# Masked graph attention, sigmoid, residual add and layer normalisation over 16 batches

A Trainium2 kernel in raw Bass, and a series of changes to it. Each change is traced through the code, then its result is given.

The kernel treats 16 batches as pairs `(q, i)` with number `n = 2 * i + q`, and doubles many buffers by the parity `q`. Sync loads `x` and `adj`, spreads the query factors through DRAM and stores the result; the tensor engine transposes, projects and forms each head; ScalarE copies, takes exponentials and `tanh`; VectorE builds weights, adds heads and normalises; gpsimd takes the power for `rstd`. The attention weight of a pair is `max(RD, BD)` times the adjacency, with a column of ones in `G` giving the row sum and `empty_row` marking rows without neighbours. The tensor, scalar and vector engines prepare batch n+1 while they run the heads of batch n, and VectorE finishes batch n-1 at heads 1, 2 and 3. Ordering, within one engine as well as between engines, comes mostly from counting semaphores, whose targets `wait` usually computes from the batch number.

## The reference

~~~python
import numpy as np
import jax
import jax.numpy as jnp
def _softmax(x, axis=-1):
    return jax.nn.softmax(x, axis=axis)
def _gelu(x):
    return jax.nn.gelu(x, approximate=True)
def _silu(x):
    return jax.nn.silu(x)
def _sigmoid(x):
    return jax.nn.sigmoid(x)
def _layernorm(x, axis=-1, eps=1e-05):
    m = jnp.mean(x, axis=axis, keepdims=True)
    v = jnp.var(x, axis=axis, keepdims=True)
    return (x - m) / jnp.sqrt(v + eps)
def _scatter_add(tgt, idx, src, axis=0):
    return tgt.at[idx].add(src)
def _segment_sum(src, seg, n):
    return jax.ops.segment_sum(src, seg, n)
kernel_name = 'mk_adj_resnorm_d1_adj_r2_8eed48'
def setup_inputs(seed: int=0):
    np.random.seed(seed)
    _w = jnp.asarray
    def _rec_inputs():
        import jax
        import jax.numpy as jnp
        _gk = jax.random.key(seed)
        x = -0.0005207 + 1.001 * jax.random.normal(jax.random.fold_in(_gk, 1), (16, 512, 128), jnp.float32)
        _a = jax.random.bernoulli(jax.random.fold_in(_gk, 2), 0.015625, (16, 512, 512))
        _af = _a.astype(jnp.float32)
        adj = _af
        return (x, adj)
    x, adj = _rec_inputs()
    def _L0_gnn_setup():
        import jax, jax.numpy as jnp
        import numpy as np
        DIM = 128
        HEADS = 8
        BS = 8
        N = 512
        NEG = -1000000000.0
        key = jax.random.key(seed)
        ks = jax.random.split(key, 8)
        feats = jax.random.normal(ks[0], (BS, N, DIM), dtype=jnp.float32)
        adj_mat = (jax.random.uniform(ks[1], (BS, N, N)) < 0.1).astype(jnp.float32)
        s = 1.0 / np.sqrt(DIM)
        fc_w = jax.random.normal(ks[2], (DIM, DIM * HEADS), dtype=jnp.float32) * s
        fc_b = jnp.zeros((DIM * HEADS,), dtype=jnp.float32)
        q_w = jax.random.normal(ks[3], (DIM, 1), dtype=jnp.float32) * s
        q_b = jnp.zeros((1,), dtype=jnp.float32)
        k_w = jax.random.normal(ks[4], (DIM, 1), dtype=jnp.float32) * s
        k_b = jnp.zeros((1,), dtype=jnp.float32)
        fp_w = jax.random.normal(ks[5], (DIM * HEADS, DIM), dtype=jnp.float32) * (1.0 / np.sqrt(DIM * HEADS))
        fp_b = jnp.zeros((DIM,), dtype=jnp.float32)
        return {'feats': feats, 'adj_mat': adj_mat, 'fc_w': fc_w, 'fc_b': fc_b, 'q_w': q_w, 'q_b': q_b, 'k_w': k_w, 'k_b': k_b, 'fp_w': fp_w, 'fp_b': fp_b}
    _L0_gnn_all = _L0_gnn_setup()
    _L0_gnn_in = {k: v for k, v in _L0_gnn_all.items() if k in ('fc_w', 'fc_b', 'q_w', 'q_b', 'k_w', 'k_b', 'fp_w', 'fp_b')}
    del _L0_gnn_all
    return {'x': x, 'adj': adj, 'L0_gnn_fc_w': _L0_gnn_in['fc_w'], 'L0_gnn_fc_b': _L0_gnn_in['fc_b'], 'L0_gnn_q_w': _L0_gnn_in['q_w'], 'L0_gnn_q_b': _L0_gnn_in['q_b'], 'L0_gnn_k_w': _L0_gnn_in['k_w'], 'L0_gnn_k_b': _L0_gnn_in['k_b'], 'L0_gnn_fp_w': _L0_gnn_in['fp_w'], 'L0_gnn_fp_b': _L0_gnn_in['fp_b']}
def reference(x, adj, L0_gnn_fc_w, L0_gnn_fc_b, L0_gnn_q_w, L0_gnn_q_b, L0_gnn_k_w, L0_gnn_k_b, L0_gnn_fp_w, L0_gnn_fp_b):
    import jax
    import jax.numpy as jnp
    def _L0_gnn_ref(feats, adj_mat, fc_w, fc_b, q_w, q_b, k_w, k_b, fp_w, fp_b):
        import jax, jax.numpy as jnp
        import numpy as np
        DIM = 128
        HEADS = 8
        BS = 8
        N = 512
        NEG = -1000000000.0
        bs, n, dim = feats.shape
        feat_proj = (feats @ fc_w + fc_b).reshape(bs, n, HEADS, dim).transpose(0, 2, 1, 3)
        q = feat_proj @ q_w + q_b
        k = feat_proj @ k_w + k_b
        logits = q + jnp.swapaxes(k, -1, -2)
        masked = logits + (1.0 - adj_mat[:, None]) * NEG
        masked = jax.nn.leaky_relu(masked, negative_slope=0.01)
        attn = jax.nn.softmax(masked, axis=-1)
        out = attn @ feat_proj
        out = out.transpose(0, 2, 1, 3).reshape(bs, n, HEADS * dim)
        out = out @ fp_w + fp_b + feats
        return jax.nn.sigmoid(out)
    x = _layernorm(x + _L0_gnn_ref(x, adj, L0_gnn_fc_w, L0_gnn_fc_b, L0_gnn_q_w, L0_gnn_q_b, L0_gnn_k_w, L0_gnn_k_b, L0_gnn_fp_w, L0_gnn_fp_b), axis=-1)
    return x
_drawn_inputs = setup_inputs
def setup_inputs(seed=0):
    import zlib
    import numpy as np
    out = dict(_drawn_inputs(seed))
    spreads = {'L0_gnn_fc_b': (0.0, 0.458), 'L0_gnn_fp_b': (0.0, 0.478)}
    factors = {'L0_gnn_q_w': 3.061}
    for name, (base, spread) in spreads.items():
        noise = np.random.default_rng([zlib.crc32(name.encode()), seed]).standard_normal(out[name].shape)
        drawn = base * np.exp(spread * noise) if base else spread * noise
        out[name] = jnp.asarray(drawn.astype(out[name].dtype))
    for name, factor in factors.items():
        out[name] = (out[name] * factor).astype(out[name].dtype)
    return out
~~~

## The kernel

This version passes the check below.

~~~python
from contextlib import ExitStack
import concourse.bass as bass
from concourse import mybir
def graph_attention_resnorm(nc, x, adj, fc_w, fc_b, q_w, q_b, k_w, k_b, fp_w, fp_b, out):
    F32 = mybir.dt.float32
    ALU = mybir.AluOpType
    ACT = mybir.ActivationFunctionType
    AX = mybir.AxisListType
    BATCHES, N, D = x.shape
    H = fc_w.shape[1] // D
    P = 128
    NC = N // P
    HALF = H // 2
    GU = NC * 2
    SLOPE = 0.01
    EPS = 1e-5
    SHIFT = 32.0
    TINY = 1e-30
    ROWS = 48
    K0 = 32
    COLS = D + 1
    NT = 2
    NP = 4
    AHEAD = 2
    assert P == D and H + H <= 16 and BATCHES % 2 == 0
    ctx = ExitStack()
    with ctx:
        def sb(name, shape):
            return ctx.enter_context(nc.sbuf_tensor(name, shape, F32))
        def pb(name, shape):
            return ctx.enter_context(nc.psum_tensor(name, shape, F32))
        def sem(name):
            return ctx.enter_context(nc.semaphore(name))
        W = [sb(f"W{n}", [P, NC, N]) for n in range(NP)]
        ident = sb("ident", [P, P])
        ones = sb("ones", [P, P])
        minus_half = sb("minus_half", [P, NC])
        fcw = sb("fcw", [P, H, D])
        fpw = sb("fpw", [P, H, D])
        qw_bc = sb("qw_bc", [P, D])
        kw_bc = sb("kw_bc", [P, D])
        fcb_rows = sb("fcb_rows", [H, D])
        fcb_cols = sb("fcb_cols", [P, H])
        fpb_row = sb("fpb_row", [1, D])
        qb_col = sb("qb_col", [H, 1])
        kb_col = sb("kb_col", [H, 1])
        qkw = sb("qkw", [H, D])
        row_const = sb("row_const", [H, 4])
        scratch = W[0][:].rearrange("p a b -> p (a b)")[:, 0:H * D].rearrange("p (h d) -> p h d", h=H)
        scratch2 = W[1][:].rearrange("p a b -> p (a b)")[:, 0:H * D].rearrange("p (h d) -> p h d", h=H)
        fcb_spread = sb("fcb_spread", [P, P])
        w_rows = sb("w_rows", [P, ROWS])
        row_scale = sb("row_scale", [ROWS, 1])
        row_negscale = sb("row_negscale", [ROWS, 1])
        row_bias = sb("row_bias", [ROWS, 1])
        V = sb("V", [P, H, D])
        v_sum = sb("v_sum", [P, D])
        out_const = sb("out_const", [P, D])
        x_in = [sb(f"x_in{q}", [P, NC, D]) for q in range(2)]
        adj_in = [sb(f"adj_in{q}", [P, NC, N]) for q in range(2)]
        xT = [sb(f"xT{q}", [P, N]) for q in range(2)]
        adjT = [sb(f"adjT{q}", [P, NC, N]) for q in range(2)]
        R_bc = [sb(f"R_bc{q}", [P, H, N]) for q in range(2)]
        G = [sb(f"G{q}", [P, NC, H, COLS]) for q in range(2)]
        BD = [sb(f"BD{q}", [P, NC, 16]) for q in range(2)]
        x_const = [sb(f"x_const{q}", [P, NC, D]) for q in range(2)]
        x_half = [sb(f"x_half{q}", [P, NC, D]) for q in range(2)]
        mean_out = [sb(f"mean_out{q}", [P, D]) for q in range(2)]
        acc = [sb(f"acc{q}", [P, NC, D]) for q in range(2)]
        result = [sb(f"result{q}", [P, NC, D]) for q in range(2)]
        x_sum = sb("x_sum", [P, 1])
        x_mean_bc = sb("x_mean_bc", [P, P])
        k_max = sb("k_max", [ROWS, 1])
        q_kmax = sb("q_kmax", [H, 1])
        row_exp = sb("row_exp", [P, N])
        R_rows = sb("R_rows", [H, N])
        tanh_z = sb("tanh_z", [P, NC, D])
        y = sb("y", [P, NC, D])
        bn = sb("bn", [P, NC, 6])
        mean_var = sb("mean_var", [P, NC, 2])
        var_eps = sb("var_eps", [P, NC])
        rstd = sb("rstd", [P, NC])
        empty_row = sb("empty_row", [P, NC])
        row_sum = sb("row_sum", [P, NC])
        row_inv = sb("row_inv", [P, NC])
        RD = sb("RD", [P, NT, NC, N])
        R_dram = nc.dram_tensor("R_dram", [2, H, N], F32, kind="Internal").ap()
        ps_head = [pb(f"ps_head{n}", [P, 2, 512]) for n in range(2)]
        ps_proj = [pb(f"ps_proj{n}", [P, 512]) for n in range(2)]
        ps_misc = pb("ps_misc", [P, 512])
        ps_adj = pb("ps_adj", [P, 512])
        def head_out(g, cols):
            v = ps_head[g % 2][:, :, 0:2 * COLS].rearrange("p a (c m) -> p a c m", m=COLS)
            return v[:, :, :, cols]
        s_weights = sem("weights_loaded")
        s_ident = sem("ident_steps")
        s_set = sem("setup_vector_steps")
        s_wt_ps = sem("wT_in_psum")
        s_wt = sem("wT_copied")
        s_v_ps = sem("v_in_psum")
        s_v = sem("v_copied")
        s_cols_ps = sem("fcb_cols_in_psum")
        s_fcb = sem("fcb_spread")
        s_const_ps = sem("out_const_in_psum")
        s_const = sem("out_const_ready")
        s_tables = sem("tables_ready")
        s_x = [sem(f"x_loaded{q}") for q in range(2)]
        s_adj = [sem(f"adj_loaded{q}") for q in range(2)]
        s_rst = sem("R_rows_stored")
        s_rbc = [sem(f"R_broadcast{q}") for q in range(2)]
        s_out = [sem(f"out_stored{q}") for q in range(2)]
        s_xt_ps = sem("xT_in_psum")
        s_xt = sem("xT_ready")
        s_rows_ps = sem("rows_in_psum")
        s_kmax = sem("k_max_steps")
        s_bias = sem("row_bias_ready")
        s_exp = sem("row_exp_ready")
        s_clamp = sem("R_rows_ready")
        s_bd_ps = sem("bd_in_psum")
        s_bd = sem("bd_ready")
        s_adj_ps = sem("adjT_in_psum")
        s_adjt = sem("adjT_ready")
        s_proj_ps = sem("proj_in_psum")
        s_proj = sem("proj_ready")
        s_xmean = sem("x_mean_ready")
        s_mean_ps = sem("mean_out_in_psum")
        s_mean = sem("mean_out_ready")
        s_xres = sem("x_residuals_ready")
        s_rd = sem("rd_tiles_ready")
        s_w = sem("weight_tiles_ready")
        s_head = sem("head_in_psum")
        s_norm = sem("head_added")
        s_sum = sem("row_sum_steps")
        s_z = sem("z_ready")
        s_tanh = sem("tanh_ready")
        s_y = sem("y_steps")
        s_aggr = sem("mean_var_ready")
        s_var = sem("variance_ready")
        s_rstd = sem("rstd_ready")
        s_res = sem("result_ready")
        x_v = x.rearrange("b (c p) d -> b p c d", p=P)
        adj_v = adj.rearrange("b (c p) n -> b p c n", p=P)
        out_v = out.rearrange("b (c p) d -> b p c d", p=P)
        def number(b):
            return b[1] * 2 + b[0]
        def after(b, n=1):
            k = b[0] + n
            return (k % 2, b[1] + k // 2)
        def is_loop(v):
            return not isinstance(v, int)
        def is_batch(b, n):
            return not is_loop(b[1]) and number(b) == n
        def up_to(b, per_batch, n):
            return b[1] * (2 * per_batch) + (b[0] * per_batch + n)
        def wait(eng, s, b, per_batch, n):
            count = up_to(b, per_batch, n)
            if is_loop(count) or count > 0:
                eng.wait_ge(s, count)
        def batches(eng, body):
            body((0, 0))
            with eng.Fori(0, BATCHES // 2 - 1) as i:
                body((1, i))
                body((0, i + 1))
            body((1, BATCHES // 2 - 1))
        block = ctx.enter_context(nc.Block())
        @block.sync
        def _(sp):
            sp.dma_start(x_in[0][:], x_v[0]).then_inc(s_x[0], 16)
            sp.dma_start(fcw[:], fc_w.rearrange("c (h d) -> c h d", h=H)).then_inc(s_weights, 16)
            sp.dma_start(qw_bc[:], q_w.rearrange("d o -> o d").broadcast_to([P, D])).then_inc(s_weights, 16)
            sp.dma_start(kw_bc[:], k_w.rearrange("d o -> o d").broadcast_to([P, D])).then_inc(s_weights, 16)
            sp.dma_start(fcb_rows[:], fc_b.rearrange("(h d) -> h d", h=H)).then_inc(s_weights, 16)
            sp.dma_start(qb_col[:], q_b.rearrange("(a n) -> a n", a=1).broadcast_to([H, 1])).then_inc(s_weights, 16)
            sp.dma_start(kb_col[:], k_b.rearrange("(a n) -> a n", a=1).broadcast_to([H, 1])).then_inc(s_weights, 16)
            sp.dma_start(fpb_row[:], fp_b.rearrange("(a n) -> a n", a=1)).then_inc(s_weights, 16)
            sp.dma_start(fpw[:], fp_w.rearrange("(h d) n -> d h n", h=H)).then_inc(s_weights, 16)
            sp.dma_start(adj_in[0][:], adj_v[0]).then_inc(s_adj[0], 16)
            sp.dma_start(x_in[1][:], x_v[1]).then_inc(s_x[1], 16)
            sp.dma_start(adj_in[1][:], adj_v[1]).then_inc(s_adj[1], 16)
            def spread_R(b):
                q = b[0]
                wait(sp, s_clamp, b, 1, 1)
                sp.dma_start(R_dram[q], R_rows[:]).then_inc(s_rst, 16)
                wait(sp, s_rst, b, 16, 16)
                wait(sp, s_rd, b, H * NC, -H * NC)
                src = R_dram[q].rearrange("(a h) n -> a (h n)", a=1).broadcast_to([P, H * N])
                sp.dma_start(R_bc[q][:].rearrange("p h n -> p (h n)"), src).then_inc(s_rbc[q], 16)
            def load(b):
                q = b[0]
                wait(sp, s_xt, b, 1, -1)
                wait(sp, s_xres, b, 1, -1)
                sp.dma_start(x_in[q][:], x_v[number(b)]).then_inc(s_x[q], 16)
                wait(sp, s_adjt, b, NC, -NC)
                sp.dma_start(adj_in[q][:], adj_v[number(b)]).then_inc(s_adj[q], 16)
            def store(b):
                wait(sp, s_res, b, 1, 1)
                sp.dma_start(out_v[number(b)], result[b[0]][:]).then_inc(s_out[b[0]], 16)
            def body(b):
                if is_loop(b[1]) or number(b) + 2 < BATCHES:
                    load(after(b, 2))
                if not is_batch(b, BATCHES - 1):
                    spread_R(after(b))
                if not is_batch(b, 0):
                    store(after(b, -1))
            spread_R((0, 0))
            body((0, 0))
            with sp.Fori(0, BATCHES // 2 - 2) as i:
                body((1, i))
                body((0, i + 1))
            for n in range(BATCHES - 3, BATCHES):
                body((n % 2, n // 2))
            store((1, BATCHES // 2 - 1))
            for q in range(2):
                sp.wait_ge(s_out[q], 16 * (BATCHES // 2))
        @block.gpsimd
        def _(pool):
            pool.memset(ident[:], 0.0).then_inc(s_ident, 1)
            pool.memset(minus_half[:], -0.5).then_inc(s_ident, 1)
            pool.wait_ge(s_ident, 2)
            pool.affine_select(out=ident[:], in_=ident[:], compare_op=ALU.not_equal, fill=1.0, base=0,
                               pattern=[[-1, P]], channel_multiplier=1).then_inc(s_ident, 1)
            def body(b):
                wait(pool, s_var, b, 1, 1)
                wait(pool, s_res, b, 1, 0)
                if is_loop(b[1]) or b[1] > 0:
                    pool.wait_ge(s_out[b[0]], b[1] * 16)
                pool.tensor_tensor(rstd[:], var_eps[:], minus_half[:], ALU.pow).then_inc(s_rstd, 1)
            body((0, 0))
            body((1, 0))
            with pool.Fori(0, BATCHES // 2 - 1) as i:
                body((0, i + 1))
                body((1, i + 1))
        @block.scalar
        def _(act):
            for n in range(2):
                act.wait_ge(s_wt_ps, n + 1)
                act.activation(scratch[:, HALF * n:HALF * (n + 1), :],
                               ps_proj[n][:].rearrange("p (h d) -> p h d", h=HALF), ACT.Copy).then_inc(s_wt, 1)
            for n in range(2):
                act.wait_ge(s_v_ps, n + 1)
                act.activation(V[:, HALF * n:HALF * (n + 1), :],
                               ps_head[n][:, 0, :].rearrange("p (h d) -> p h d", h=HALF),
                               ACT.Copy).then_inc(s_v, 1)
            def xt_copy(b):
                wait(act, s_xt_ps, b, 1, 1)
                wait(act, s_xmean, b, 1, 0)
                act.activation(xT[b[0]][:], ps_misc[:], ACT.Copy, accum_out=x_sum[:]).then_inc(s_xt, 1)
            def adj_copy(b, jc):
                wait(act, s_adj_ps, b, NC, jc + 1)
                act.activation(adjT[b[0]][:, jc, :], ps_adj[:], ACT.Copy).then_inc(s_adjt, 1)
            def rows_exp(b):
                wait(act, s_bias, b, 1, 1)
                wait(act, s_clamp, b, 1, 0)
                wait(act, s_bd_ps, b, 1, 0)
                act.activation(row_exp[0:ROWS, :], ps_misc[0:ROWS, :], ACT.Exp, bias=row_bias[:],
                               scale=row_scale[:]).then_inc(s_exp, 1)
            def proj_copy(b, u):
                wait(act, s_proj_ps, b, GU, u + 1)
                jc, half = u // 2, u % 2
                act.activation(G[b[0]][:, jc, HALF * half:HALF * (half + 1), 0:D],
                               ps_proj[u % 2][:].rearrange("p (h d) -> p h d", h=HALF),
                               ACT.Copy).then_inc(s_proj, 1)
            def mean_copy(b):
                wait(act, s_mean_ps, b, 1, 1)
                act.activation(mean_out[b[0]][:], ps_misc[:, 0:D], ACT.Copy).then_inc(s_mean, 1)
            def rd_tiles(b, h):
                q = b[0]
                if h == 0:
                    act.wait_ge(s_rbc[q], b[1] * 16 + 16)
                    wait(act, s_bd, b, 1, 1)
                for jc in range(NC):
                    wait(act, s_w, b, H * NC, (h - NT) * NC + jc + 1)
                    act.activation(RD[:, h % NT, jc, :], R_bc[q][:, h, :], ACT.Copy,
                                   scale=BD[q][:, jc, H + h:H + h + 1]).then_inc(s_rd, 1)
            def tanh(b):
                wait(act, s_z, b, 1, 1)
                act.activation(tanh_z[:], acc[b[0]][:], ACT.Tanh, scale=0.5).then_inc(s_tanh, 1)
            def prepare(b, slot):
                if slot == 1:
                    adj_copy(b, 0)
                    rows_exp(b)
                if slot == 2:
                    adj_copy(b, 1)
                    proj_copy(b, 0)
                if slot == 3:
                    proj_copy(b, 1)
                    proj_copy(b, 2)
                if slot == 4:
                    proj_copy(b, 3)
                    proj_copy(b, 4)
                    adj_copy(b, 2)
                if slot == 5:
                    proj_copy(b, 5)
                    proj_copy(b, 6)
                    adj_copy(b, 3)
                if slot == 6:
                    proj_copy(b, 7)
                    mean_copy(b)
            def body(b):
                final = is_batch(b, BATCHES - 1)
                for h in range(H):
                    if h == 0 and not final:
                        xt_copy(after(b))
                    if h + AHEAD < H:
                        rd_tiles(b, h + AHEAD)
                    elif not final:
                        rd_tiles(after(b), h + AHEAD - H)
                    if h == 0 and not is_batch(b, 0):
                        tanh(after(b, -1))
                    if not final:
                        prepare(after(b), h)
            xt_copy((0, 0))
            for slot in range(H):
                prepare((0, 0), slot)
            for h in range(AHEAD):
                rd_tiles((0, 0), h)
            batches(act, body)
            tanh((1, BATCHES // 2 - 1))
        @block.tensor
        def _(pe):
            pe.wait_ge(s_weights, 8 * 16)
            pe.wait_ge(s_ident, 3)
            for n in range(2):
                for k in range(HALF):
                    t = pe.transpose(ps_proj[n][:, k * D:(k + 1) * D], fcw[:, HALF * n + k, :], ident[:])
                t.then_inc(s_wt_ps, 1)
            pe.transpose(ps_misc[:, 0:H], fcb_rows[:], ident[0:H, 0:H]).then_inc(s_cols_ps, 1)
            for n in range(2):
                pe.wait_ge(s_wt, n + 1)
                for k in range(HALF):
                    h = HALF * n + k
                    m = pe.matmul(ps_head[n][:, 0, k * D:(k + 1) * D], scratch[:, h, :], fpw[:, h, :],
                                  start=True, stop=True)
                m.then_inc(s_v_ps, 1)
            for h in range(H):
                pe.wait_ge(s_fcb, h + 1)
                pe.matmul(ps_adj[:, 0:D], x_mean_bc[:] if h % 2 else fcb_spread[:], fpw[:, h, :],
                          start=h == 0, stop=False).then_inc(s_const_ps, 1)
            pe.wait_ge(s_tables, 1)
            pe.matmul(ps_adj[:, 0:D], ones[0:1, :], fpb_row[:], start=False, stop=True).then_inc(s_const_ps, 1)
            pe.wait_ge(s_const, 1)
            pe.wait_ge(s_v, 2)
            def xt(b):
                q = b[0]
                pe.wait_ge(s_x[q], b[1] * 16 + 16)
                wait(pe, s_mean, b, 1, 0)
                for c in range(NC):
                    t = pe.transpose(ps_misc[:, c * P:(c + 1) * P], x_in[q][:, c, :], ident[:])
                t.then_inc(s_xt_ps, 1)
            def rows(b):
                wait(pe, s_xt, b, 1, 1)
                pe.matmul(ps_misc[0:ROWS, :], w_rows[:], xT[b[0]][:], start=True, stop=True).then_inc(s_rows_ps, 1)
            def adj_t(b, jc):
                q = b[0]
                if jc == 0:
                    pe.wait_ge(s_adj[q], b[1] * 16 + 16)
                wait(pe, s_adjt, b, NC, jc)
                for ic in range(NC):
                    t = pe.transpose(ps_adj[:, ic * P:(ic + 1) * P], adj_in[q][:, ic, jc * P:(jc + 1) * P], ident[:])
                t.then_inc(s_adj_ps, 1)
            def bd(b):
                wait(pe, s_exp, b, 1, 1)
                for c in range(NC):
                    t = pe.transpose(ps_misc[:, c * P:(c + 1) * P], row_exp[:, c * P:(c + 1) * P], ident[:])
                t.then_inc(s_bd_ps, 1)
            def proj(b, u):
                jc, half = u // 2, u % 2
                wait(pe, s_proj, b, GU, u - 1)
                pe.matmul(ps_proj[u % 2][:], xT[b[0]][:, jc * P:(jc + 1) * P],
                          V[:, HALF * half:HALF * (half + 1), :], start=True, stop=True).then_inc(s_proj_ps, 1)
            def mean(b):
                wait(pe, s_xmean, b, 1, 1)
                wait(pe, s_bd, b, 1, 1)
                pe.matmul(ps_misc[:, 0:D], x_mean_bc[:], v_sum[:], start=True, stop=True).then_inc(s_mean_ps, 1)
            def prepare(b, slot):
                if slot == 0:
                    rows(b)
                    adj_t(b, 0)
                if slot == 1:
                    adj_t(b, 1)
                    proj(b, 0)
                if slot == 2:
                    bd(b)
                    proj(b, 1)
                    proj(b, 2)
                if slot == 3:
                    proj(b, 3)
                    proj(b, 4)
                    adj_t(b, 2)
                if slot == 4:
                    proj(b, 5)
                    proj(b, 6)
                    adj_t(b, 3)
                if slot == 5:
                    proj(b, 7)
                    mean(b)
            def head(b, h):
                if h == 0:
                    wait(pe, s_proj, b, GU, GU)
                wait(pe, s_norm, b, H, h - 1)
                for ic in range(NC):
                    for jc in range(NC):
                        if ic == 0:
                            wait(pe, s_w, b, H * NC, h * NC + jc + 1)
                        o = (ic % 2) * COLS
                        m = pe.matmul(ps_head[h % 2][:, ic // 2, o:o + COLS],
                                      W[h % NP][:, jc, ic * P:(ic + 1) * P], G[b[0]][:, jc, h, :],
                                      start=jc == 0, stop=jc == NC - 1)
                m.then_inc(s_head, 1)
            def body(b):
                final = is_batch(b, BATCHES - 1)
                if not final:
                    xt(after(b))
                for h in range(H):
                    head(b, h)
                    if not final:
                        prepare(after(b), h)
            xt((0, 0))
            for slot in range(H):
                prepare((0, 0), slot)
            batches(pe, body)
        @block.vector
        def _(dve):
            steps = [0]
            def step(ins):
                steps[0] += 1
                ins.then_inc(s_set, 1)
                dve.wait_ge(s_set, steps[0])
            step(dve.memset(ones[:], 1.0))
            step(dve.memset(w_rows[:], 0.0))
            step(dve.memset(row_bias[:], 0.0))
            step(dve.memset(row_exp[:], 0.0))
            step(dve.memset(row_scale[:], 0.0))
            for q in range(2):
                step(dve.memset(G[q][:, :, :, D:D + 1], 1.0))
            step(dve.memset(row_scale[0:H, :], SLOPE - 1.0))
            step(dve.memset(row_scale[K0:K0 + 2 * H, :], SLOPE))
            step(dve.memset(row_scale[K0:K0 + H, :], 1.0))
            step(dve.tensor_scalar(row_negscale[:], row_scale[:], -1.0, None, ALU.mult))
            dve.wait_ge(s_weights, 8 * 16)
            step(dve.tensor_tensor(scratch2[:], fcw[:], qw_bc[:].unsqueeze(1).broadcast_to([P, H, D]), ALU.mult))
            step(dve.tensor_reduce(w_rows[:, 0:H], scratch2[:], AX.X, ALU.add))
            step(dve.tensor_tensor(scratch2[:], fcw[:], kw_bc[:].unsqueeze(1).broadcast_to([P, H, D]), ALU.mult))
            step(dve.tensor_reduce(w_rows[:, K0:K0 + H], scratch2[:], AX.X, ALU.add))
            step(dve.tensor_copy(w_rows[:, K0 + H:K0 + 2 * H], w_rows[:, K0:K0 + H]))
            step(dve.tensor_tensor(qkw[:], qw_bc[0:H, :], kw_bc[0:H, :], ALU.add))
            step(dve.tensor_tensor(qkw[:], qkw[:], fcb_rows[:], ALU.mult))
            step(dve.tensor_reduce(row_const[:, 0:1], qkw[:], AX.X, ALU.add))
            step(dve.tensor_tensor(row_const[:, 1:2], row_const[:, 0:1], qb_col[:], ALU.add))
            step(dve.tensor_tensor(row_const[:, 2:3], row_const[:, 1:2], kb_col[:], ALU.add))
            step(dve.tensor_scalar(row_const[:, 3:4], row_const[:, 2:3], SLOPE - 1.0, None, ALU.mult))
            dve.wait_ge(s_cols_ps, 1)
            step(dve.tensor_copy(fcb_cols[:], ps_misc[:, 0:H]))
            for h in range(H):
                if h >= 2:
                    dve.wait_ge(s_const_ps, h - 1)
                dst = x_mean_bc if h % 2 else fcb_spread
                dve.tensor_scalar(dst[:], ones[:], fcb_cols[:, h:h + 1], None, ALU.mult).then_inc(s_fcb, 1)
            dve.wait_ge(s_v, 2)
            step(dve.tensor_reduce(v_sum[:], V[:].rearrange("p h d -> p d h"), AX.X, ALU.add))
            dve.nop().then_inc(s_tables, 1)
            dve.wait_ge(s_const_ps, H + 1)
            dve.tensor_copy(out_const[:], ps_adj[:, 0:D]).then_inc(s_const, 1)
            dve.wait_ge(s_const, 1)
            def row_bias_of(b):
                wait(dve, s_mean_ps, b, 1, 0)
                wait(dve, s_xt, b, 1, 1)
                dve.tensor_scalar(x_mean_bc[:], ones[:], x_sum[:], 1.0 / N, ALU.mult, ALU.mult).then_inc(s_xmean, 1)
                wait(dve, s_rows_ps, b, 1, 1)
                wait(dve, s_exp, b, 1, 0)
                dve.tensor_reduce(k_max[K0:K0 + 2 * H, :], ps_misc[K0:K0 + 2 * H, :], AX.X,
                                  ALU.max).then_inc(s_kmax, 1)
                wait(dve, s_kmax, b, 2, 1)
                dve.tensor_scalar(row_bias[K0:K0 + 2 * H, :], k_max[K0:K0 + 2 * H, :],
                                  row_negscale[K0:K0 + 2 * H, :], SHIFT, ALU.mult, ALU.add)
                dve.tensor_copy(q_kmax[:], k_max[K0:K0 + H, :]).then_inc(s_kmax, 1)
                wait(dve, s_kmax, b, 2, 2)
                dve.tensor_scalar(row_bias[0:H, :], q_kmax[:], SLOPE - 1.0, row_const[:, 3:4],
                                  ALU.mult, ALU.add).then_inc(s_bias, 1)
            def clamp(b):
                wait(dve, s_exp, b, 1, 1)
                wait(dve, s_rst, b, 16, 0)
                dve.tensor_scalar(R_rows[:], row_exp[0:H, :], 1.0, None, ALU.min).then_inc(s_clamp, 1)
            def bd_copy(b):
                wait(dve, s_bd_ps, b, 1, 1)
                wait(dve, s_rd, b, H * NC, -H * NC)
                dve.tensor_copy(BD[b[0]][:],
                                ps_misc[:].rearrange("p (c r) -> p c r", r=P)[:, :, K0:K0 + 2 * H]
                                ).then_inc(s_bd, 1)
            def residuals(b):
                q = b[0]
                dve.wait_ge(s_x[q], b[1] * 16 + 16)
                dve.tensor_tensor(x_const[q][:], x_in[q][:], out_const[:].unsqueeze(1).broadcast_to([P, NC, D]),
                                  ALU.add)
                dve.tensor_scalar(x_half[q][:], x_in[q][:], 0.5, None, ALU.add).then_inc(s_xres, 1)
            def weights(b, h):
                q = b[0]
                wait(dve, s_head, b, H, h - NP + 1)
                for jc in range(NC):
                    if h == 0:
                        wait(dve, s_adjt, b, NC, jc + 1)
                    wait(dve, s_rd, b, H * NC, h * NC + jc + 1)
                    if h == 0 and jc == 0:
                        wait(dve, s_bd, b, 1, 1)
                    dve.scalar_tensor_tensor(out=W[h % NP][:, jc, :], in0=RD[:, h % NT, jc, :],
                                             scalar=BD[q][:, jc, h:h + 1], in1=adjT[q][:, jc, :],
                                             op0=ALU.max, op1=ALU.mult).then_inc(s_w, 1)
            def add_head(b, h):
                q = b[0]
                wait(dve, s_head, b, H, h + 1)
                wait(dve, s_sum, b, 2 * H, 2 * h)
                sums = head_out(h, slice(D, D + 1))
                dst = row_sum[:].rearrange("p (a c m) -> p a c m", a=2, m=1)
                if h == 0:
                    wait(dve, s_z, b, 1, 0)
                    dve.tensor_scalar(empty_row[:].rearrange("p (a c m) -> p a c m", a=2, m=1), sums, 0.0, None,
                                      ALU.is_equal)
                dve.tensor_scalar(dst, sums, TINY, None, ALU.max).then_inc(s_sum, 1)
                wait(dve, s_sum, b, 2 * H, 2 * h + 1)
                dve.reciprocal(row_inv[:], row_sum[:]).then_inc(s_sum, 1)
                wait(dve, s_sum, b, 2 * H, 2 * h + 2)
                if h == 0:
                    wait(dve, s_xres, b, 1, 1)
                else:
                    wait(dve, s_norm, b, H, h)
                for ic in range(NC):
                    v = head_out(h, slice(0, D))[:, ic // 2, ic % 2, :]
                    base = x_const[q] if h == 0 else acc[q]
                    n = dve.scalar_tensor_tensor(out=acc[q][:, ic, :], in0=v, scalar=row_inv[:, ic:ic + 1],
                                                 in1=base[:, ic, :], op0=ALU.mult, op1=ALU.add)
                if h == H - 1:
                    n.then_inc(s_norm, 1)
                    wait(dve, s_norm, b, H, H)
                    wait(dve, s_mean, b, 1, 1)
                    for ic in range(NC):
                        n = dve.scalar_tensor_tensor(out=acc[q][:, ic, :], in0=mean_out[q][:],
                                                     scalar=empty_row[:, ic:ic + 1], in1=acc[q][:, ic, :],
                                                     op0=ALU.mult, op1=ALU.add)
                    n.then_inc(s_z, 1)
                else:
                    n.then_inc(s_norm, 1)
            def statistics(b):
                q = b[0]
                wait(dve, s_tanh, b, 1, 1)
                dve.scalar_tensor_tensor(out=y[:], in0=tanh_z[:], scalar=0.5, in1=x_half[q][:], op0=ALU.mult,
                                         op1=ALU.add).then_inc(s_y, 1)
                wait(dve, s_y, b, 2, 1)
                for ic in range(NC):
                    n = dve.bn_stats(bn[:, ic, :], y[:, ic, :])
                n.then_inc(s_y, 1)
            def variance(b):
                for ic in range(NC):
                    n = dve.bn_aggr(mean_var[:, ic, :], bn[:, ic, :])
                n.then_inc(s_aggr, 1)
                wait(dve, s_aggr, b, 1, 1)
                dve.tensor_scalar(var_eps[:], mean_var[:, :, 1], EPS, None, ALU.add).then_inc(s_var, 1)
            def normalize(b):
                q = b[0]
                wait(dve, s_rstd, b, 1, 1)
                for ic in range(NC):
                    n = dve.tensor_scalar(result[q][:, ic, :], y[:, ic, :], mean_var[:, ic, 0:1],
                                          rstd[:, ic:ic + 1], ALU.subtract, ALU.mult)
                n.then_inc(s_res, 1)
            def prepare(b, slot):
                if slot == 1:
                    row_bias_of(b)
                if slot == 2:
                    clamp(b)
                if slot == 3:
                    bd_copy(b)
                if slot == 5:
                    residuals(b)
            def body(b):
                final = is_batch(b, BATCHES - 1)
                for h in range(H):
                    if not final:
                        prepare(after(b), h)
                    if h == 2 and not is_batch(b, 0):
                        wait(dve, s_y, after(b, -1), 2, 2)
                    if h + AHEAD < H:
                        weights(b, h + AHEAD)
                    elif not final:
                        weights(after(b), h + AHEAD - H)
                    add_head(b, h)
                    if not is_batch(b, 0):
                        if h == 1:
                            statistics(after(b, -1))
                        if h == 2:
                            variance(after(b, -1))
                        if h == 3:
                            normalize(after(b, -1))
            for slot in range(H):
                prepare((0, 0), slot)
            for h in range(AHEAD):
                weights((0, 0), h)
            batches(dve, body)
            last = (1, BATCHES // 2 - 1)
            statistics(last)
            wait(dve, s_y, last, 2, 2)
            variance(last)
            normalize(last)
_INS = ["x", "adj", "L0_gnn_fc_w", "L0_gnn_fc_b", "L0_gnn_q_w", "L0_gnn_q_b", "L0_gnn_k_w", "L0_gnn_k_b",
        "L0_gnn_fp_w", "L0_gnn_fp_b"]
def kernel(**inputs):
    import numpy as np
    import concourse.bacc as bacc
    from concourse.bass_utils import run_bass_kernel_spmd
    nc = bacc.Bacc("TRN2", target_bir_lowering=False, num_devices=1)
    arrays, args = {}, []
    for name in _INS:
        a = np.ascontiguousarray(inputs[name])
        arrays[f"in_{name}"] = a
        args.append(nc.dram_tensor(f"in_{name}", a.shape, mybir.dt.from_np(a.dtype), kind="ExternalInput").ap())
    shape = inputs["x"].shape
    args.append(nc.dram_tensor("out", shape, mybir.dt.from_np(np.dtype("float32")), kind="ExternalOutput").ap())
    graph_attention_resnorm(nc, *args)
    r = run_bass_kernel_spmd(nc, [arrays], core_ids=[0])
    return r.results[0]["out"]
~~~

## The check

Each version is built for the chip and then run in the instruction-level simulator with its race detector on. The run must end, and the outputs must be finite and agree with the reference within bounds. A version can fail by a data race (a PSUM bank conflict among them), a semaphore race, a deadlock, NaN or inf, wrong values, a read of memory that it has not written, or a refusal by the build. The simulator fills memory that was never written with NaN and refuses most reads of bytes that still belong to an earlier tile.

## Change 1, to the kernel above

~~~diff
--- before.py
+++ after.py
@@ -512,7 +512,6 @@
                 sums = head_out(h, slice(D, D + 1))
                 dst = row_sum[:].rearrange("p (a c m) -> p a c m", a=2, m=1)
                 if h == 0:
-                    wait(dve, s_z, b, 1, 0)
                     dve.tensor_scalar(empty_row[:].rearrange("p (a c m) -> p a c m", a=2, m=1), sums, 0.0, None,
                                       ALU.is_equal)
                 dve.tensor_scalar(dst, sums, TINY, None, ALU.max).then_inc(s_sum, 1)
@@ -521,6 +520,7 @@
                 wait(dve, s_sum, b, 2 * H, 2 * h + 2)
                 if h == 0:
                     wait(dve, s_xres, b, 1, 1)
+                    wait(dve, s_tanh, b, 1, -1)
                 else:
                     wait(dve, s_norm, b, H, h)
                 for ic in range(NC):
~~~

The change drops the `s_z` wait before `add_head` writes `empty_row` for a new batch, and adds an `s_tanh` wait before the first head writes `acc`. Two things are to be checked: whether the previous batch's reads of `empty_row` come before its rewrite, and whether `tanh` has finished reading `acc[q]` two batches back before `add_head` overwrites it.

`empty_row` is read by the four closing `scalar_tensor_tensor` instructions of head 7, and the last of them raises `s_z`. For batch 1 VectorE then issues the four instructions of `weights(b, 2)` and enters `add_head(b, 0)`. The waits on that path are `s_head` at 7, `s_rd` at 41 to 44, `s_head` at 9 and `s_sum` at 16.

`s_sum` 16 comes from the `reciprocal` of batch 0's head 7, before the reads. `s_head` 9 needs `s_norm` 7 and `s_w` 36, also raised before them. `s_rd` 41 to 44 comes from `rd_tiles`, which ScalarE issues ahead of the `tanh` that waits on `s_z`. So the `is_equal` write is not ordered after the four reads. The chip's FIFO queue, with four instructions in between, would take the reads first, but the race detector needs a wait.

For `acc[q]`, the new wait names n-1, reached by `tanh` of batch n-2, and `statistics` of n-2 already waited for it. That holds, but it stands after the `empty_row` write and concerns an older batch. The write is a data race.

Verdict: it fails with a data race.

Result: the version failed with a data race.

~~~text
RaceCondition: Single-core race (core 0)
WRITE(empty_row) without proper synchronization with prior op READ(empty_row) which is DVE instruction #141, but this WRITE is only synchronized with DVE instructions through #140.
Prior Instruction I-2271 : DVE TensorScalarPtr wait:S[mean_out_ready]>=1 out=[dt.float32@acc0_set:[[512, 128], [1, 128]]] in=[dt.float32@mean_out0_set:[[128, 128], [1, 128]], dt.float32@empty_row_set:[[4, 128], [1, 1]], dt.float32@acc0_set:[[512, 128], [1, 128]]] op0=AluOpType.mult reverse0=False op1=AluOpType.add reverse1=False apply_transpose=False is_tensor_scalar_addr=False is_scalar_tensor_tensor=True is_tensor_tensor_scan=False negate_second_output=False 
[cut]
~~~

## Change 2, to the kernel above

~~~diff
--- before.py
+++ after.py
@@ -146,22 +146,20 @@
         def after(b, n=1):
             k = b[0] + n
             return (k % 2, b[1] + k // 2)
-        def is_loop(v):
-            return not isinstance(v, int)
         def is_batch(b, n):
-            return not is_loop(b[1]) and number(b) == n
+            return isinstance(b[1], int) and number(b) == n
         def up_to(b, per_batch, n):
             return b[1] * (2 * per_batch) + (b[0] * per_batch + n)
         def wait(eng, s, b, per_batch, n):
             count = up_to(b, per_batch, n)
-            if is_loop(count) or count > 0:
+            if not isinstance(count, int) or count > 0:
                 eng.wait_ge(s, count)
-        def batches(eng, body):
-            body((0, 0))
+        def batches(eng, first, body, last, body_end=None):
+            first((0, 0))
             with eng.Fori(0, BATCHES // 2 - 1) as i:
                 body((1, i))
                 body((0, i + 1))
-            body((1, BATCHES // 2 - 1))
+            last((1, BATCHES // 2 - 1))
         block = ctx.enter_context(nc.Block())
         @block.sync
         def _(sp):
@@ -196,7 +194,7 @@
                 wait(sp, s_res, b, 1, 1)
                 sp.dma_start(out_v[number(b)], result[b[0]][:]).then_inc(s_out[b[0]], 16)
             def body(b):
-                if is_loop(b[1]) or number(b) + 2 < BATCHES:
+                if not (isinstance(b[1], int) and number(b) + 2 >= BATCHES):
                     load(after(b, 2))
                 if not is_batch(b, BATCHES - 1):
                     spread_R(after(b))
@@ -222,14 +220,8 @@
             def body(b):
                 wait(pool, s_var, b, 1, 1)
                 wait(pool, s_res, b, 1, 0)
-                if is_loop(b[1]) or b[1] > 0:
-                    pool.wait_ge(s_out[b[0]], b[1] * 16)
                 pool.tensor_tensor(rstd[:], var_eps[:], minus_half[:], ALU.pow).then_inc(s_rstd, 1)
-            body((0, 0))
-            body((1, 0))
-            with pool.Fori(0, BATCHES // 2 - 1) as i:
-                body((0, i + 1))
-                body((1, i + 1))
+            batches(pool, body, body, body)
         @block.scalar
         def _(act):
             for n in range(2):
@@ -274,6 +266,7 @@
                                    scale=BD[q][:, jc, H + h:H + h + 1]).then_inc(s_rd, 1)
             def tanh(b):
                 wait(act, s_z, b, 1, 1)
+                wait(act, s_y, b, 2, 0)
                 act.activation(tanh_z[:], acc[b[0]][:], ACT.Tanh, scale=0.5).then_inc(s_tanh, 1)
             def prepare(b, slot):
                 if slot == 1:
@@ -314,7 +307,7 @@
                 prepare((0, 0), slot)
             for h in range(AHEAD):
                 rd_tiles((0, 0), h)
-            batches(act, body)
+            batches(act, body, body, body)
             tanh((1, BATCHES // 2 - 1))
         @block.tensor
         def _(pe):
@@ -418,7 +411,7 @@
             xt((0, 0))
             for slot in range(H):
                 prepare((0, 0), slot)
-            batches(pe, body)
+            batches(pe, body, body, body)
         @block.vector
         def _(dve):
             steps = [0]
@@ -512,7 +505,6 @@
                 sums = head_out(h, slice(D, D + 1))
                 dst = row_sum[:].rearrange("p (a c m) -> p a c m", a=2, m=1)
                 if h == 0:
-                    wait(dve, s_z, b, 1, 0)
                     dve.tensor_scalar(empty_row[:].rearrange("p (a c m) -> p a c m", a=2, m=1), sums, 0.0, None,
                                       ALU.is_equal)
                 dve.tensor_scalar(dst, sums, TINY, None, ALU.max).then_inc(s_sum, 1)
@@ -521,6 +513,7 @@
                 wait(dve, s_sum, b, 2 * H, 2 * h + 2)
                 if h == 0:
                     wait(dve, s_xres, b, 1, 1)
+                    wait(dve, s_tanh, b, 1, -1)
                 else:
                     wait(dve, s_norm, b, H, h)
                 for ic in range(NC):
@@ -542,6 +535,7 @@
             def statistics(b):
                 q = b[0]
                 wait(dve, s_tanh, b, 1, 1)
+                wait(dve, s_res, b, 1, 0)
                 dve.scalar_tensor_tensor(out=y[:], in0=tanh_z[:], scalar=0.5, in1=x_half[q][:], op0=ALU.mult,
                                          op1=ALU.add).then_inc(s_y, 1)
                 wait(dve, s_y, b, 2, 1)
@@ -553,10 +547,13 @@
                     n = dve.bn_aggr(mean_var[:, ic, :], bn[:, ic, :])
                 n.then_inc(s_aggr, 1)
                 wait(dve, s_aggr, b, 1, 1)
+                wait(dve, s_rstd, b, 1, 0)
                 dve.tensor_scalar(var_eps[:], mean_var[:, :, 1], EPS, None, ALU.add).then_inc(s_var, 1)
             def normalize(b):
                 q = b[0]
                 wait(dve, s_rstd, b, 1, 1)
+                if not (isinstance(b[1], int) and b[1] == 0):
+                    dve.wait_ge(s_out[q], b[1] * 16)
                 for ic in range(NC):
                     n = dve.tensor_scalar(result[q][:, ic, :], y[:, ic, :], mean_var[:, ic, 0:1],
                                           rstd[:, ic:ic + 1], ALU.subtract, ALU.mult)
@@ -593,7 +590,7 @@
                 prepare((0, 0), slot)
             for h in range(AHEAD):
                 weights((0, 0), h)
-            batches(dve, body)
+            batches(dve, body, body, body)
             last = (1, BATCHES // 2 - 1)
             statistics(last)
             wait(dve, s_y, last, 2, 2)
~~~

The change moves the `s_out` wait from the gpsimd body to `normalize`, routes gpsimd through `batches`, adds waits around `tanh`, `statistics` and `variance`, and drops the `s_z` wait. Two things are to be checked: whether each `result[q]` is stored before `normalize` rewrites it, and whether the previous batch's reads of `empty_row` come before `add_head` rewrites it.

`store` adds 16 to `s_out[q]` per batch of parity `q`, so the batches before `(q, i)` bring it to 16·i. `normalize` waits `dve.wait_ge(s_out[q], b[1] * 16)` ahead of its four writes, which covers the store of `(q, i - 1)`. The first place holds.

`empty_row` is read by the last four `scalar_tensor_tensor` instructions of head 7, which end by raising `s_z`. In batch 1 VectorE then waits for `s_head` 7, `s_rd` 41 to 44, `s_head` 9 and `s_sum` 16 before the `is_equal` write. `s_sum` 16 and the `s_norm` 7 and `s_w` 36 behind `s_head` 9 are raised before the reads. `rd_tiles` raises `s_rd` ahead of the `tanh` that waits for `s_z`.

The added vector waits stand behind that write: `s_tanh` later in head 0, the others at heads 1 to 3. The write can therefore pass the reads as the race detector counts order, though the chip's FIFO queue, with four `weights` instructions in between, would read first. It is a data race.

Verdict: it fails with a data race.

Result: the version failed with a data race.

~~~text
RaceCondition: Single-core race (core 0)
WRITE(empty_row) without proper synchronization with prior op READ(empty_row) which is DVE instruction #141, but this WRITE is only synchronized with DVE instructions through #140.
Prior Instruction I-2279 : DVE TensorScalarPtr wait:S[mean_out_ready]>=1 out=[dt.float32@acc0_set:[[512, 128], [1, 128]]] in=[dt.float32@mean_out0_set:[[128, 128], [1, 128]], dt.float32@empty_row_set:[[4, 128], [1, 1]], dt.float32@acc0_set:[[512, 128], [1, 128]]] op0=AluOpType.mult reverse0=False op1=AluOpType.add reverse1=False apply_transpose=False is_tensor_scalar_addr=False is_scalar_tensor_tensor=True is_tensor_tensor_scan=False negate_second_output=False 
[cut]
~~~

## Change 3, to the kernel above

~~~diff
--- before.py
+++ after.py
@@ -154,14 +154,14 @@
             return b[1] * (2 * per_batch) + (b[0] * per_batch + n)
         def wait(eng, s, b, per_batch, n):
             count = up_to(b, per_batch, n)
-            if is_loop(count) or count > 0:
+            if not isinstance(count, int) or count > 0:
                 eng.wait_ge(s, count)
-        def batches(eng, body):
-            body((0, 0))
+        def batches(eng, first, body, last, body_end=None):
+            first((0, 0))
             with eng.Fori(0, BATCHES // 2 - 1) as i:
                 body((1, i))
                 body((0, i + 1))
-            body((1, BATCHES // 2 - 1))
+            last((1, BATCHES // 2 - 1))
         block = ctx.enter_context(nc.Block())
         @block.sync
         def _(sp):
@@ -196,7 +196,7 @@
                 wait(sp, s_res, b, 1, 1)
                 sp.dma_start(out_v[number(b)], result[b[0]][:]).then_inc(s_out[b[0]], 16)
             def body(b):
-                if is_loop(b[1]) or number(b) + 2 < BATCHES:
+                if not (isinstance(b[1], int) and number(b) + 2 >= BATCHES):
                     load(after(b, 2))
                 if not is_batch(b, BATCHES - 1):
                     spread_R(after(b))
@@ -222,14 +222,8 @@
             def body(b):
                 wait(pool, s_var, b, 1, 1)
                 wait(pool, s_res, b, 1, 0)
-                if is_loop(b[1]) or b[1] > 0:
-                    pool.wait_ge(s_out[b[0]], b[1] * 16)
                 pool.tensor_tensor(rstd[:], var_eps[:], minus_half[:], ALU.pow).then_inc(s_rstd, 1)
-            body((0, 0))
-            body((1, 0))
-            with pool.Fori(0, BATCHES // 2 - 1) as i:
-                body((0, i + 1))
-                body((1, i + 1))
+            batches(pool, body, body, body)
         @block.scalar
         def _(act):
             for n in range(2):
@@ -274,6 +268,7 @@
                                    scale=BD[q][:, jc, H + h:H + h + 1]).then_inc(s_rd, 1)
             def tanh(b):
                 wait(act, s_z, b, 1, 1)
+                wait(act, s_y, b, 2, 0)
                 act.activation(tanh_z[:], acc[b[0]][:], ACT.Tanh, scale=0.5).then_inc(s_tanh, 1)
             def prepare(b, slot):
                 if slot == 1:
@@ -314,7 +309,7 @@
                 prepare((0, 0), slot)
             for h in range(AHEAD):
                 rd_tiles((0, 0), h)
-            batches(act, body)
+            batches(act, body, body, body)
             tanh((1, BATCHES // 2 - 1))
         @block.tensor
         def _(pe):
@@ -418,7 +413,7 @@
             xt((0, 0))
             for slot in range(H):
                 prepare((0, 0), slot)
-            batches(pe, body)
+            batches(pe, body, body, body)
         @block.vector
         def _(dve):
             steps = [0]
@@ -521,6 +516,7 @@
                 wait(dve, s_sum, b, 2 * H, 2 * h + 2)
                 if h == 0:
                     wait(dve, s_xres, b, 1, 1)
+                    wait(dve, s_tanh, b, 1, -1)
                 else:
                     wait(dve, s_norm, b, H, h)
                 for ic in range(NC):
@@ -542,6 +538,7 @@
             def statistics(b):
                 q = b[0]
                 wait(dve, s_tanh, b, 1, 1)
+                wait(dve, s_res, b, 1, 0)
                 dve.scalar_tensor_tensor(out=y[:], in0=tanh_z[:], scalar=0.5, in1=x_half[q][:], op0=ALU.mult,
                                          op1=ALU.add).then_inc(s_y, 1)
                 wait(dve, s_y, b, 2, 1)
@@ -553,10 +550,13 @@
                     n = dve.bn_aggr(mean_var[:, ic, :], bn[:, ic, :])
                 n.then_inc(s_aggr, 1)
                 wait(dve, s_aggr, b, 1, 1)
+                wait(dve, s_rstd, b, 1, 0)
                 dve.tensor_scalar(var_eps[:], mean_var[:, :, 1], EPS, None, ALU.add).then_inc(s_var, 1)
             def normalize(b):
                 q = b[0]
                 wait(dve, s_rstd, b, 1, 1)
+                if not (isinstance(b[1], int) and b[1] == 0):
+                    dve.wait_ge(s_out[q], b[1] * 16)
                 for ic in range(NC):
                     n = dve.tensor_scalar(result[q][:, ic, :], y[:, ic, :], mean_var[:, ic, 0:1],
                                           rstd[:, ic:ic + 1], ALU.subtract, ALU.mult)
@@ -593,7 +593,7 @@
                 prepare((0, 0), slot)
             for h in range(AHEAD):
                 weights((0, 0), h)
-            batches(dve, body)
+            batches(dve, body, body, body)
             last = (1, BATCHES // 2 - 1)
             statistics(last)
             wait(dve, s_y, last, 2, 2)
~~~

The change moves the `s_out` wait from the gpsimd body to `normalize`, routes gpsimd through `batches`, and adds waits in `tanh`, `add_head`, `statistics` and `variance`. Two things are to be checked: whether the `s_out[q]` count in `normalize` covers the store of the previous contents of `result[q]`, and whether every added wait names a count reachable without a cycle between engines.

Each `store` adds 16 to `s_out[q]`, and batch `(q, i)` is preceded by i batches of its parity. `normalize` waits for `b[1] * 16` directly before its four writes to `result[q]`, so the store of `(q, i - 1)`, the previous contents, has landed in full. At i = 0 nothing was stored and the count is 0. The first place holds.

For batch n, `tanh`, `statistics`, `variance` and `normalize` run in body n+1, or after the loop for batch 15. `s_y` at 2n comes from `statistics` of n-1 at head 1 of body n, which waits for the earlier `tanh` of n-1 and for `s_res` n-1, raised in body n-1. `s_tanh` at n-1 comes from `tanh` of n-2. `s_res` at n comes from `normalize` of n-1 in body n. `s_rstd` at n comes from gpsimd, after `s_var` n and `s_res` n-1.

The store of n-2 sits in sync's body n-1 behind `load` of n+1 and `spread_R` of n, whose `s_xres` n and `s_clamp` n+1 VectorE raises in bodies n-2 and n-1. Gpsimd still runs 1 + 14 + 1 = 16 bodies. Every added wait points to earlier work, so no circle closes.

Verdict: it passes the check.

Result: the version passed the check.

## Change 4, on top of change 3

~~~diff
--- before.py
+++ after.py
@@ -146,10 +146,8 @@
         def after(b, n=1):
             k = b[0] + n
             return (k % 2, b[1] + k // 2)
-        def is_loop(v):
-            return not isinstance(v, int)
         def is_batch(b, n):
-            return not is_loop(b[1]) and number(b) == n
+            return isinstance(b[1], int) and number(b) == n
         def up_to(b, per_batch, n):
             return b[1] * (2 * per_batch) + (b[0] * per_batch + n)
         def wait(eng, s, b, per_batch, n):
@@ -421,23 +419,23 @@
                 steps[0] += 1
                 ins.then_inc(s_set, 1)
                 dve.wait_ge(s_set, steps[0])
-            step(dve.memset(ones[:], 1.0))
-            step(dve.memset(w_rows[:], 0.0))
-            step(dve.memset(row_bias[:], 0.0))
-            step(dve.memset(row_exp[:], 0.0))
-            step(dve.memset(row_scale[:], 0.0))
+            dve.memset(ones[:], 1.0)
+            dve.memset(w_rows[:], 0.0)
+            dve.memset(row_bias[:], 0.0)
+            dve.memset(row_exp[:], 0.0)
+            dve.memset(row_scale[:], 0.0)
             for q in range(2):
-                step(dve.memset(G[q][:, :, :, D:D + 1], 1.0))
+                dve.memset(G[q][:, :, :, D:D + 1], 1.0)
             step(dve.memset(row_scale[0:H, :], SLOPE - 1.0))
             step(dve.memset(row_scale[K0:K0 + 2 * H, :], SLOPE))
             step(dve.memset(row_scale[K0:K0 + H, :], 1.0))
-            step(dve.tensor_scalar(row_negscale[:], row_scale[:], -1.0, None, ALU.mult))
+            dve.tensor_scalar(row_negscale[:], row_scale[:], -1.0, None, ALU.mult)
             dve.wait_ge(s_weights, 8 * 16)
             step(dve.tensor_tensor(scratch2[:], fcw[:], qw_bc[:].unsqueeze(1).broadcast_to([P, H, D]), ALU.mult))
             step(dve.tensor_reduce(w_rows[:, 0:H], scratch2[:], AX.X, ALU.add))
             step(dve.tensor_tensor(scratch2[:], fcw[:], kw_bc[:].unsqueeze(1).broadcast_to([P, H, D]), ALU.mult))
             step(dve.tensor_reduce(w_rows[:, K0:K0 + H], scratch2[:], AX.X, ALU.add))
-            step(dve.tensor_copy(w_rows[:, K0 + H:K0 + 2 * H], w_rows[:, K0:K0 + H]))
+            dve.tensor_copy(w_rows[:, K0 + H:K0 + 2 * H], w_rows[:, K0:K0 + H])
             step(dve.tensor_tensor(qkw[:], qw_bc[0:H, :], kw_bc[0:H, :], ALU.add))
             step(dve.tensor_tensor(qkw[:], qkw[:], fcb_rows[:], ALU.mult))
             step(dve.tensor_reduce(row_const[:, 0:1], qkw[:], AX.X, ALU.add))
@@ -507,7 +505,6 @@
                 sums = head_out(h, slice(D, D + 1))
                 dst = row_sum[:].rearrange("p (a c m) -> p a c m", a=2, m=1)
                 if h == 0:
-                    wait(dve, s_z, b, 1, 0)
                     dve.tensor_scalar(empty_row[:].rearrange("p (a c m) -> p a c m", a=2, m=1), sums, 0.0, None,
                                       ALU.is_equal)
                 dve.tensor_scalar(dst, sums, TINY, None, ALU.max).then_inc(s_sum, 1)
@@ -546,6 +543,8 @@
                     n = dve.bn_stats(bn[:, ic, :], y[:, ic, :])
                 n.then_inc(s_y, 1)
             def variance(b):
+                dve.wait_ge(s_tables, 1)
+                wait(dve, s_y, b, 2, 2)
                 for ic in range(NC):
                     n = dve.bn_aggr(mean_var[:, ic, :], bn[:, ic, :])
                 n.then_inc(s_aggr, 1)
@@ -575,8 +574,6 @@
                 for h in range(H):
                     if not final:
                         prepare(after(b), h)
-                    if h == 2 and not is_batch(b, 0):
-                        wait(dve, s_y, after(b, -1), 2, 2)
                     if h + AHEAD < H:
                         weights(b, h + AHEAD)
                     elif not final:
@@ -596,7 +593,6 @@
             batches(dve, body, body, body)
             last = (1, BATCHES // 2 - 1)
             statistics(last)
-            wait(dve, s_y, last, 2, 2)
             variance(last)
             normalize(last)
 _INS = ["x", "adj", "L0_gnn_fc_w", "L0_gnn_fc_b", "L0_gnn_q_w", "L0_gnn_q_b", "L0_gnn_k_w", "L0_gnn_k_b",
~~~

The change removes the per-instruction wait from several setup instructions, drops the `s_z` wait in `add_head`, and moves the `s_y` wait into `variance`. Two things are to be checked: whether the setup writes to `row_scale`, `w_rows` and `row_exp` stay ordered before overlapping writes and later readers, and whether the previous batch's reads of `empty_row` come before its rewrite.

`dve.memset(row_scale[:], 0.0)` writes all 48 rows and now raises no semaphore; two memsets of `G` follow. Next comes `step(dve.memset(row_scale[0:H, :], SLOPE - 1.0))`, which writes rows 0 to 7 again. Its `step` waits for `s_set` at 1 only after issuing it, and it is the first stepped instruction. VectorE has thus passed no wait before this second write, and the two writes to rows 0 to 7 have no semaphore order. On the chip the FIFO queue would take them in order; the race detector requires the wait.

`w_rows` is better placed: the three stepped memsets stand between its memset and `tensor_reduce` into `w_rows[:, 0:H]`. `row_exp` is next written by ScalarE behind `s_bias`, far later.

`empty_row` holds a second fault. Batch 1 rewrites it after `s_head` 9 and `s_sum` 16, neither of which follows batch 0's four closing reads. That write comes in the loop over batches, whereas `row_scale` is overwritten in the setup, so the data race on `row_scale` is met first.

Verdict: it fails with a data race.

Result: the version failed with a data race.

~~~text
RaceCondition: Single-core race (core 0)
WRITE(row_scale) without proper synchronization with prior op WRITE(row_scale) which is DVE instruction #5, but this WRITE is only synchronized with DVE instructions through #0.
Prior Instruction I-1993 : DVE Memset out=[dt.float32@row_scale_set:[[1, 48], [1, 1]]] mode=Const constant=0 
Current Instruction I-1996 : DVE Memset out=[dt.float32@row_scale_set:[[1, 8], [1, 1]]] mode=Const constant=3212669092  update:S[setup_vector_steps]++1
~~~

## Change 5, on top of change 3

~~~diff
--- before.py
+++ after.py
@@ -146,10 +146,8 @@
         def after(b, n=1):
             k = b[0] + n
             return (k % 2, b[1] + k // 2)
-        def is_loop(v):
-            return not isinstance(v, int)
         def is_batch(b, n):
-            return not is_loop(b[1]) and number(b) == n
+            return isinstance(b[1], int) and number(b) == n
         def up_to(b, per_batch, n):
             return b[1] * (2 * per_batch) + (b[0] * per_batch + n)
         def wait(eng, s, b, per_batch, n):
@@ -516,7 +514,6 @@
                 wait(dve, s_sum, b, 2 * H, 2 * h + 2)
                 if h == 0:
                     wait(dve, s_xres, b, 1, 1)
-                    wait(dve, s_tanh, b, 1, -1)
                 else:
                     wait(dve, s_norm, b, H, h)
                 for ic in range(NC):
@@ -538,7 +535,6 @@
             def statistics(b):
                 q = b[0]
                 wait(dve, s_tanh, b, 1, 1)
-                wait(dve, s_res, b, 1, 0)
                 dve.scalar_tensor_tensor(out=y[:], in0=tanh_z[:], scalar=0.5, in1=x_half[q][:], op0=ALU.mult,
                                          op1=ALU.add).then_inc(s_y, 1)
                 wait(dve, s_y, b, 2, 1)
~~~

The change inlines `is_loop` into `is_batch` and removes the `s_tanh` wait in `add_head` and the `s_res` wait in `statistics`. Two things are to be checked: whether `tanh` has read `acc[q]` before the first head two batches later overwrites it, and whether `normalize` has read `y` before the next batch's `statistics` rewrites it.

`tanh` of batch n-2 reads `acc[q]` and raises `s_tanh` to n-1. `statistics` of n-2, at head 1 of VectorE's body n-1, starts with `wait(dve, s_tanh, b, 1, 1)`, which names that same n-1. The first head of batch n, which overwrites `acc[q]`, is issued by VectorE in body n, after that wait. The first place holds.

`normalize` of n-1 reads `y` at head 3 of body n. At head 7 of the same body VectorE issues the four closing `scalar_tensor_tensor` instructions, the last raising `s_z` to n+1. `tanh` of n waits for n+1, and `statistics` of n waits for the `s_tanh` n+1 that it raises. The Trainium skill, "PSUM — Partial Sum Buffer", states that the vector queue is strictly FIFO, and four heads with their own `s_sum` waits separate `normalize` from the `s_z` increment. So the reads of `y` are over.

The final `statistics` takes the same path through `s_z` 16 and `s_tanh` 16. `is_batch` keeps its meaning, since `is_loop` was the negated `isinstance`. Both buffers stay ordered.

Verdict: it passes the check.

Result: the version passed the check.

## Change 6, on top of change 5

~~~diff
--- before.py
+++ after.py
@@ -435,7 +435,7 @@
             step(dve.tensor_reduce(w_rows[:, 0:H], scratch2[:], AX.X, ALU.add))
             step(dve.tensor_tensor(scratch2[:], fcw[:], kw_bc[:].unsqueeze(1).broadcast_to([P, H, D]), ALU.mult))
             step(dve.tensor_reduce(w_rows[:, K0:K0 + H], scratch2[:], AX.X, ALU.add))
-            step(dve.tensor_copy(w_rows[:, K0 + H:K0 + 2 * H], w_rows[:, K0:K0 + H]))
+            dve.tensor_copy(w_rows[:, K0 + H:K0 + 2 * H], w_rows[:, K0:K0 + H])
             step(dve.tensor_tensor(qkw[:], qw_bc[0:H, :], kw_bc[0:H, :], ALU.add))
             step(dve.tensor_tensor(qkw[:], qkw[:], fcb_rows[:], ALU.mult))
             step(dve.tensor_reduce(row_const[:, 0:1], qkw[:], AX.X, ALU.add))
@@ -478,7 +478,7 @@
                 wait(dve, s_bd_ps, b, 1, 1)
                 wait(dve, s_rd, b, H * NC, -H * NC)
                 dve.tensor_copy(BD[b[0]][:],
-                                ps_misc[:].rearrange("p (c r) -> p c r", r=P)[:, :, K0:K0 + 2 * H]
+                                ps_misc[:, 0:NC * ROWS].rearrange("p (c r) -> p c r", r=ROWS)[:, :, K0:K0 + 2 * H]
                                 ).then_inc(s_bd, 1)
             def residuals(b):
                 q = b[0]
@@ -514,6 +514,7 @@
                 wait(dve, s_sum, b, 2 * H, 2 * h + 2)
                 if h == 0:
                     wait(dve, s_xres, b, 1, 1)
+                    wait(dve, s_tanh, b, 1, -1)
                 else:
                     wait(dve, s_norm, b, H, h)
                 for ic in range(NC):
@@ -535,6 +536,7 @@
             def statistics(b):
                 q = b[0]
                 wait(dve, s_tanh, b, 1, 1)
+                wait(dve, s_res, b, 1, 0)
                 dve.scalar_tensor_tensor(out=y[:], in0=tanh_z[:], scalar=0.5, in1=x_half[q][:], op0=ALU.mult,
                                          op1=ALU.add).then_inc(s_y, 1)
                 wait(dve, s_y, b, 2, 1)
~~~

The change removes the wait after the `w_rows` copy, makes `bd_copy` read `ps_misc` in blocks of `ROWS` columns, and adds `s_tanh` and `s_res` waits. Two things are to be checked: whether the copied `w_rows` columns are complete before `rows` reads them, and whether the columns `bd_copy` reads are those where `bd` places the transposed rows.

The copy into `w_rows[:, K0 + H:K0 + 2 * H]` reads columns that a stepped `tensor_reduce` completed. Six stepped instructions on `qkw` and `row_const` follow it on VectorE's FIFO queue, and `s_const` is raised later still. The tensor engine passes `pe.wait_ge(s_const, 1)` before any `rows`, so the copy is complete. The first place holds.

`bd` transposes `row_exp[:, c * P:(c + 1) * P]` into `ps_misc[:, c * P:(c + 1) * P]`, so row r lands in column 128·c + r. The key factors, rows 32 to 47, lie at columns 32, 160, 288 and 416 onward. `bd_copy` now reads 48·c + 32 onward: 32, 80, 128 and 176.

Only c = 0 matches. Columns 80 to 95 and 176 to 191 hold rows 80 to 95 of block 0 and 48 to 63 of block 1, which the setup memset to 0.0 and `rows_exp` never touches. Columns 128 to 143 hold rows 0 to 15 of block 1: the query factors in rows 0 to 7, and ones, from a zero scale and bias, in rows 8 to 15. `BD` is zero for two chunks of 128 neighbours and wrong for a third, so the attention weights, and the output, are wrong.

Verdict: it gives wrong values.

Result: the version gave wrong values.

~~~text
output 0 (16, 512, 128): relative error 1.123e-01 (under 2e-2 is asked for); farthest at (7, 489, 1): -0.8643172979354858 for -1.5981837511062622
~~~

## Change 7, on top of change 5

~~~diff
--- before.py
+++ after.py
@@ -435,7 +435,7 @@
             step(dve.tensor_reduce(w_rows[:, 0:H], scratch2[:], AX.X, ALU.add))
             step(dve.tensor_tensor(scratch2[:], fcw[:], kw_bc[:].unsqueeze(1).broadcast_to([P, H, D]), ALU.mult))
             step(dve.tensor_reduce(w_rows[:, K0:K0 + H], scratch2[:], AX.X, ALU.add))
-            step(dve.tensor_copy(w_rows[:, K0 + H:K0 + 2 * H], w_rows[:, K0:K0 + H]))
+            dve.tensor_copy(w_rows[:, K0 + H:K0 + 2 * H], w_rows[:, K0:K0 + H])
             step(dve.tensor_tensor(qkw[:], qw_bc[0:H, :], kw_bc[0:H, :], ALU.add))
             step(dve.tensor_tensor(qkw[:], qkw[:], fcb_rows[:], ALU.mult))
             step(dve.tensor_reduce(row_const[:, 0:1], qkw[:], AX.X, ALU.add))
@@ -514,6 +514,7 @@
                 wait(dve, s_sum, b, 2 * H, 2 * h + 2)
                 if h == 0:
                     wait(dve, s_xres, b, 1, 1)
+                    wait(dve, s_tanh, b, 1, -1)
                 else:
                     wait(dve, s_norm, b, H, h)
                 for ic in range(NC):
@@ -535,6 +536,7 @@
             def statistics(b):
                 q = b[0]
                 wait(dve, s_tanh, b, 1, 1)
+                wait(dve, s_res, b, 1, 0)
                 dve.scalar_tensor_tensor(out=y[:], in0=tanh_z[:], scalar=0.5, in1=x_half[q][:], op0=ALU.mult,
                                          op1=ALU.add).then_inc(s_y, 1)
                 wait(dve, s_y, b, 2, 1)
~~~

The change removes the wait after the copy into the last `H` columns of `w_rows` and adds an `s_tanh` wait in `add_head` and an `s_res` wait in `statistics`. Two things are to be checked: whether that copy is complete before `rows` reads `w_rows`, and whether the added waits name counts that are reached before the vector engine would block on them.

The copy into `w_rows[:, K0 + H:K0 + 2 * H]` reads columns that the stepped `tensor_reduce` before it completed. After it VectorE issues six stepped instructions on `qkw` and `row_const`, then the `fcb_cols` copy, eight `tensor_scalar` writes, the `v_sum` reduction and the `out_const` copy that raises `s_const`. `s_const` is raised by a later instruction of the same FIFO queue. The tensor engine waits `pe.wait_ge(s_const, 1)` before its first `xt` and `rows`, so `w_rows` is complete. `step` counts its own calls, so the `s_set` targets stay right.

The wait in `add_head` for batch n names `s_tanh` n-1, raised by `tanh` of n-2. `statistics` of n-2, in body n-1, already waited for that value. For batches 0 and 1 the count is not above zero.

The wait in `statistics` for batch n, in body n+1, names `s_res` n. `normalize` of n-1 raises it from head 3 of body n, earlier on the same queue. Neither wait can block on later work.

Verdict: it passes the check.

Result: the version passed the check.
